# A change to a kernel

A Trainium2 kernel in raw Bass. Each change is traced through the code before it is run; then its result is given, and at the end why.

## The inputs

The reference program's inputs, by name, type and shape:

~~~text
L0_attn_x: float32 [4, 512, 256]
L0_attn_Wq: float32 [256, 256]
L0_attn_Wk: float32 [256, 256]
L0_attn_Wv: float32 [256, 256]
L0_attn_Wo: float32 [256, 256]
L0_ffn_gate_w: float32 [16, 256]
L0_ffn_expert_gate_up: float32 [16, 352, 256]
L0_ffn_expert_down: float32 [16, 256, 176]
L0_ffn_shared_gate_up: float32 [1408, 256]
L0_ffn_shared_down: float32 [256, 704]
L0_ffn_shared_gate_vec: float32 [1, 256]
~~~

## The kernel

This version passes the check below. Parts that the changes do not touch are left out, as marked.

~~~python
import math
from contextlib import ExitStack
import concourse.bass as bass
from concourse import mybir
P = 128
B, S, D = 4, 512, 256
H, DH = 16, 16
TB = S // P
NT = B * TB
KT = D // P
E, K, I, SI = 16, 4, 176, 704
EPS = 1e-5
SLOTS = 6
SR = SLOTS * DH
MR = 3
QR = SR + MR
OCT = 8
# ... lines 18 to 21 left out
FHALF = SI % P
LCOLS = KT * 2 * I + D
SCOLS = LCOLS + D
WCOLS = SCOLS + LCOLS
PAGES = (B * S * K - E) // P + E
TWO_ONES = 1.0 + 0x3F80 / 2 ** 23
ORDER_S = [0, B - 1, 1, 2]
XROW = D + E + 1
# ... lines 30 to 36 left out
COUNTED = ("cst", "cst16", "before", "pages", "fresh", "place", "ends", "delta", "idx")
# ... lines 38 to 52 left out
BF16 = mybir.dt.bfloat16
SLOTS_OF = {0: (0, 0, 0, 1, 2, 1), 1: (1, 2, 0, 0, 0, 1)}
MAXU = [(0, 0, 8, 4), (1, 0, 4, 2), (1, 4, 4, 2)] + [(i, h, 2, 1) for i in (2, 3) for h in range(0, OCT, 2)]
# ... lines 56 to 62 stand in the diff
def second_half(item):
    return item[0] in ("score", "pv", "copy", "norm") and item[1] >= QUAD // 2 or item == ("turn1", 1)
def users_of(item):
    return A_USERS.get(item[0]) or M_USERS.get(item[0]) or P_USERS.get(item[0], "")
def apart(eng):
    eng.nop(nofuse=True)
ORDER = [
# ... lines 70 to 80 left out
    ("pv", 0, 1), ("mput", 2), ("score", 1, 0), ("score", 1, 1), ("v", 0), ("add",), ("pv", 0, 2), ("score", 1, 2),
    ("high", 2), ("copy", 0), ("max", 1, 7), ("split", 2), ("high", 3), ("pv", 0, 3), ("score", 1, 3), ("max", 1, 8),
    ("v", 1), ("mid", 2), ("mput", 3), ("pv", 1, 0), ("score", 1, 4), ("xn2",), ("max", 1, 9), ("max", 1, 10),
# ... lines 84 to 109 stand in the diff
    ("score", 2, 3), ("max", 0, 4), ("max", 0, 5), ("max", 0, 6), ("pv", 2, 0), ("max", 0, 7), ("score", 2, 4),
    ("max", 0, 8), ("pv", 2, 1), ("score", 2, 5), ("max", 0, 9), ("max", 0, 10), ("score", 3, 0), ("score", 3, 1),
    ("msplit", 0), ("pv", 2, 2), ("pv", 2, 3), ("score", 3, 2), ("copy", 2), ("score", 3, 3), ("max", 1, 0),
# ... lines 113 to 131 left out
        self.items, self.start, self.past = items, start, past
        n = {k: 0 for k in ("a", "aA", "aD", "p", "pA", "pD")}
        self.index, self.upto, self.order = {}, {}, {"a": [], "p": []}
        for item in items:
# ... lines 136 to 153 left out
A_RING, P_RING = 3, 1
def segments():
    start, out = FREE, []
    past = None
    for items in [P_ORDER, AP_ORDER] + [ORDER] * (B - 2) + [AM_ORDER, T_ORDER]:
        seg = past = Segment(items, start, past)
# ... lines 160 to 166 stand in the diff
        def sem(name):
            return ctx.enter_context(nc.semaphore(name))
        a_ps = ctx.enter_context(nc.psum_tensor("a_ps", [P, A_RING, 2, 512], F32))
# ... lines 170 to 174 left out
        xrow = t["xrow"]
        wo_hi, wo_lo, gw_hi, gw_lo = t["wo_hi"], t["wo_lo"], t["gw_hi"], t["gw_lo"]
        causal = sb("causal", [P, P], BF16)
        rope = sb("rope", [P, 2, S])
        wqkv_hi = sb("wqkv_hi", [P, KT, 3 * D], F32R)
        wqkv_lo = sb("wqkv_lo", [P, KT, 3 * D], F32R)
        assert t["choice_base"] + t["choice_bytes"] <= nc.sbuf_base
        probs = sb("probs", [P, 4, 1024])
        QT = sb("QT", [P, 2, H, S], BF16)
        KTt = sb("KTt", [P, 2, H, S], BF16)
# ... lines 185 to 187 left out
        xn = sb("xn", [P, 2, D])
        xT_hi = sb("xT_hi", [P, KT, S], F32R)
        xT_lo = sb("xT_lo", [P, KT, S], F32R)
        rot = sb("rot", [P, 2, S])
        assert nc.sbuf_base <= t["chosen_base"]
        rest = sb("rest", [P, 2, S])
        parts = sb("parts", [P, 2, 3, S], BF16)
# ... lines 195 to 199 left out
        att = sb("att", [P, S])
        rsum = sb("rsum", [P, 2, TB, QUAD])
        attn = sb("attn", [P, TB, P])
        stats = sb("stats", [P, NT, 6])
        mv = sb("mv", [P, NT, 2])
        rs = sb("rs", [P, NT])
        neg = sb("neg", [P, NT])
        shift = sb("shift", [P, NT])
# ... lines 208 to 211 left out
        mrs = sb("mrs", [P, TB])
        mshift = sb("mshift", [P, TB])
# ... lines 214 to 231 stand in the diff
        var_ready = sem("var_ready")
        root_step = sem("root_step")
        root_ready = sem("root_ready")
        mstep = sem("mstep")
        mvar_ready = sem("mvar_ready")
        scale_step = sem("scale_step")
# ... lines 238 to 241 left out
        zeros_set = sem("zeros_set")
        ids_in_sem = sem("ids_in_sem")
        mix_ready = sem("mix_ready")
        xn_ready = sem("xn_ready")
        a_ready = sem("a_ready")
        a_act = sem("a_act")
        a_dve = sem("a_dve")
# ... lines 249 to 251 left out
        roped = sem("roped")
        high_ready = sem("high_ready")
        rest_ready = sem("rest_ready")
        mid_ready = sem("mid_ready")
        low_ready = sem("low_ready")
        put_in = [sem(f"put_in{i}") for i in range(2)]
# ... lines 258 to 267 left out
        ws_qkv = staged[:, 0:KT * 3 * D].rearrange("p (k n) -> p k n", k=KT)
        ws_wo = staged[:, KT * 3 * D:KT * 4 * D].rearrange("p (k n) -> p k n", k=KT)
        ws_gw = staged[:, KT * 4 * D:KT * (4 * D + P)].rearrange("p (k n) -> p k n", k=KT)
# ... lines 271 to 277 left out
        def wait_act(eng, seg, item):
            eng.wait_ge(act_used[ring_of(seg, item)], seg.used("A", item))
        def wait_dve(eng, seg, item):
            eng.wait_ge(dve_used[ring_of(seg, item)], seg.used("D", item))
        def unit(seg, item):
            ring, n = seg.index[item]
            return (seg.start[ring] + n) % (A_RING if ring == "a" else P_RING)
        def wait_unit(eng, seg, item):
# ... lines 286 to 291 stand in the diff
                    eng.dma_start(to[s + SLOTS * (c % 2):SR:2 * SLOTS, p % 2], parts[:, c % 2, part]).then_inc(put_in[c % 2], 16)
        def run(eng, emit):
            for n, seg in enumerate(segments()):
# ... lines 295 to 300 stand in the diff
            return ap.rearrange("p (h d) -> p h d", d=DH)
# ... lines 302 to 314 stand in the diff
                rows = slice(j * ZPAGES * P, min(PAGES, (j + 1) * ZPAGES) * P)
                half = t["acc"][1 + j // 4]
                tiles = slice(j % 4 * ZACC * P, min(NT + 1, (j % 4 + 1) * ZACC) * P)
                for to, n in ((t["xs"][rows, :], XROW), (half[tiles, :], D)):
                    count = to.shape[0] // P
                    sp.dma_start(to.rearrange("(n p) d -> p n d", p=P),
                                 zeros[:, 0:n].unsqueeze(1).to_broadcast([P, count, n])).then_inc(t["xs_zeroed"], 16)
            def emit(seg, item, a, p, m):
                kind = item[0]
                if kind == "mturn":
                    g = item[1]
                    sp.wait_ge(a_act, seg.at("aA", item))
                    for part in range(MR):
                        sp.dma_start(QT[SR + part:SR + part + 1, a % 2, g * OCT:(g + 1) * OCT, :],
                                     nT[part * OCT:(part + 1) * OCT, :]).then_inc(nrows_in[g], 16)
                    if a == 0 and g == 0:
                        sp.wait_ge(zeros_set, 3)
                        sp.dma_start(t["acc"][0][NT * P:, :], zeros[:, 0:D]).then_inc(t["xs_zeroed"], 16)
                    zero(2 * a + g)
                elif kind == "hput":
                    c = item[1]
                    sp.wait_ge(high_ready, p * 4 + c + 1)
                    if p >= 2:
                        sp.wait_ge(a_ready, seg.at("a", ("score", QUAD - 1, len(SCU) - 1)))
                    lay(sp, c, p, 0)
                elif kind == "mput":
                    c = item[1]
                    sp.wait_ge(mid_ready, p * 4 + c + 1)
                    lay(sp, c, p, 1)
                    sp.wait_ge(low_ready, p * 4 + c + 1)
                    lay(sp, c, p, 2)
                elif kind == "consts":
                    sp.wait_ge(v_moved, B)
                    for j in range(1, SH):
                        sp.dma_start(t["raw_w"][:, j - 1], wsh_in[j]).then_inc(t["raw_in"][j], 16)
                    sp.wait_ge(a_dve, seg.past.at("aD", ("lturn",)))
                    sp.dma_start(t["cst"][:], cst_in).then_inc(t["cst_in"], 16)
                    sp.dma_start(t["cst16"][:], cst16_in).then_inc(t["cst_in"], 16)
# ... lines 353 to 355 left out
        def _(pool):
            def scales(n):
                c = slice(n * TB, (n + 1) * TB)
                pool.wait_ge(var_ready, n + 1)
                pool.tensor_scalar(rs[:, c], mv[:, c, 1], EPS, None, ALU.add).then_inc(scale_step, 1)
                pool.tensor_scalar(neg[:, c], mv[:, c, 0], -1.0, None, ALU.mult).then_inc(scale_step, 1)
                pool.wait_ge(scale_step, 2 * n + 1)
                pool.tensor_tensor(rs[:, c], rs[:, c], power[:, 0:TB], ALU.pow).then_inc(root_step, 1)
                pool.wait_ge(root_step, n + 1)
                pool.wait_ge(scale_step, 2 * n + 2)
                pool.tensor_tensor(shift[:, c], neg[:, c], rs[:, c], ALU.mult).then_inc(root_ready, 1)
# ... lines 367 to 369 left out
            pool.memset(zeros[:], 0.0).then_inc(zeros_set, 1)
# ... lines 371 to 378 left out
            pool.memset(V[:, :, :, DH:2 * DH], 1.0).then_inc(ones_set, 1)
            pool.wait_ge(ones_set, 1)
# ... lines 381 to 404 stand in the diff
                    pool.tensor_scalar(mrs[:], mmv[:, :, 1], EPS, None, ALU.add).then_inc(mscale_step, 1)
                    pool.tensor_scalar(mneg[:], mmv[:, :, 0], -1.0, None, ALU.mult).then_inc(mscale_step, 1)
                    pool.wait_ge(mscale_step, 2 * n - 1)
                    pool.tensor_tensor(mrs[:], mrs[:], power[:, 0:TB], ALU.pow).then_inc(mroot_step, 1)
                    pool.wait_ge(mroot_step, n)
                    pool.wait_ge(mscale_step, 2 * n)
                    pool.tensor_tensor(mshift[:], mneg[:], mrs[:], ALU.mult).then_inc(mroot_ready, 1)
                elif kind == "score":
                    q, u = item[1:]
                    j, h0, nh = SCU[u]
                    pool.wait_ge(a_act, seg.at("aA", item))
                    w = S - j * P
                    pr = probs[:, (q * len(SCU) + u) % 4, 0:nh * w].rearrange("p (h n) -> p h n", h=nh)[:, :, 0:P]
                    pool.affine_select(out=pr, in_=pr, pattern=[[0, nh], [1, P]], compare_op=ALU.is_ge,
                                       fill=0.0, base=0, channel_multiplier=-1).then_inc(masked, 1)
                elif kind == "zero":
                    pool.memset(t["count"][:], 0.0).then_inc(t["count_zeroed"], 1)
            run(pool, emit)
# ... lines 423 to 430 stand in the diff
                if kind == "xn" and p:
                    s = item[1]
                    if s == 0:
                        act.wait_ge(root_ready, p + 1)
# ... lines 435 to 446 stand in the diff
                        ins = nc.scalar.activation(mix[:, s, :], mix[:, s, :], ACT.Identity, bias=mshift[:, s:s + 1],
                                                   scale=mrs[:, s:s + 1])
                    ins.then_inc(mix_scaled, 1)
                elif kind == "xn2":
                    act.wait_ge(mroot_ready, m * 2 + 2)
                    for s in range(TB):
                        row = m * TB + s
                        ins = nc.scalar.activation(xrow[:, row, 0:D], x_all[:, row, :], ACT.Identity,
                                                   bias=mshift[:, s:s + 1], scale=mrs[:, s:s + 1])
                    ins.then_inc(mix_ready, 1)
                elif kind == "turn":
                    wait_unit(act, seg, item)
                    cols = slice(item[1] * P, (item[1] + 1) * P)
# ... lines 460 to 466 left out
                                   ).then_inc(act_used[ring_of(seg, item)], 1)
                elif kind == "high":
# ... lines 469 to 485 stand in the diff
                elif kind == "mturn":
                    wait_unit(act, seg, item)
# ... lines 488 to 491 left out
                    nc.scalar.copy(nT[:], a16[0:MR * OCT, unit(seg, item), 0:S]).then_inc(a_act, 1)
                elif kind == "score":
# ... lines 494 to 506 left out
                    nc.scalar.activation(dst, src, ACT.Exp, scale=float(DH) ** -0.5).then_inc(a_act, 1)
                elif kind == "copy":
                    n = item[1]
                    act.wait_ge(pv_done, (a * QUAD + n + 1) * TB)
                    if n % 2 == 0 and a * QUAD + n:
                        wait_unit(act, seg.past if n else seg, ("norm", (n - 1) % QUAD))
                    elif n % 2:
                        wait_unit(act, seg, ("norm", n - 1))
                    nc.scalar.copy(att[:], att_ps[:]).then_inc(att_copied, 1)
                elif kind == "turn1":
                    wait_unit(act, seg, item)
                    nc.scalar.copy(attT_hi[:, item[1], :], a_ps[:, unit(seg, item), 0, :]).then_inc(a_act, 1)
# ... lines 519 to 522 left out
                elif kind == "turn2":
                    wait_unit(act, seg, item)
                    nc.scalar.copy(x2T_hi[:], a_ps[:, unit(seg, item)]).then_inc(a_act, 1)
                elif kind == "logit":
                    wait_unit(act, seg, item)
                    nc.scalar.copy(logT[:], a_ps[:, unit(seg, item), 0, :]).then_inc(a_act, 1)
# ... lines 529 to 531 left out
        @block.vector
        def _(dve):
            x_all = t["x"]
# ... lines 535 to 541 stand in the diff
                dve.wait_ge(stat_step, n + 1)
                for i in tiles:
# ... lines 544 to 552 stand in the diff
                    ins = nc.vector.bn_stats(mstats[:, s, :], rows[:, s, :])
                ins.then_inc(mstep, 1)
                dve.wait_ge(mstep, before + 1)
# ... lines 556 to 558 left out
            def emit(seg, item, a, p, m):
                kind = item[0]
                if kind == "xn":
                    s = item[1]
# ... lines 563 to 576 stand in the diff
                    cols = slice(s * P, (s + 1) * P)
                    nc.vector.tensor_tensor(xT_lo[:, :, cols], place(seg, item)[:, 0:KT * P].rearrange(
                        "p (k n) -> p k n", k=KT), xT_hi[:, :, cols].bitcast(F32), ALU.subtract
                                            ).then_inc(dve_used[ring_of(seg, item)], 1)
                elif kind == "blk":
# ... lines 582 to 584 left out
                    if c % 2 == 0 and n:
                        dve.wait_ge(low_ready, n)
                    ps = place(seg, item)
                    nc.vector.tensor_tensor(rot[:, c % 2], ps, rope[:, 0], ALU.mult)
                    nc.vector.tensor_tensor(rest[:, 1 - c % 2], ps, rope[:, 1], ALU.mult
                                            ).then_inc(dve_used[ring_of(seg, item)], 1)
                elif kind == "split":
# ... lines 592 to 605 stand in the diff
                    i, h0, nh, hb = MAXU[u]
                    src = a_ps[:, unit(seg, item), :, 0:hb * (i + 1) * P].rearrange("p b (h n) -> p b h n", h=hb)
                    h = g * OCT + h0
                    nc.vector.tensor_reduce(nmax[:, i, h:h + nh].rearrange("p (b h) -> p b h", h=hb), src,
                                            AX.X, ALU.max, negate=True).then_inc(a_dve, 1)
                elif kind == "msplit":
# ... lines 612 to 614 left out
                    dve.wait_ge(a_dve, seg.at("aD", ("max", g, len(MAXU) - 1)))
                    nc.vector.tensor_copy(nparts[:, :, g, 0, :], nmax[:, :, o]).then_inc(nparts_step, 1)
                    dve.wait_ge(nparts_step, base + 1)
                    nc.vector.tensor_tensor(nrest[:, :, o], nmax[:, :, o], nparts[:, :, g, 0, :],
                                            ALU.subtract).then_inc(nparts_step, 1)
# ... lines 620 to 622 left out
                    nc.vector.tensor_tensor(nparts[:, :, g, 2, :], nrest[:, :, o], nparts[:, :, g, 1, :],
                                            ALU.subtract).then_inc(nparts_ready, 1)
                elif kind == "norm":
                    n = item[1]
                    wait_unit(dve, seg, item)
                    if n % 2 == 0 and a * QUAD + n:
                        wait_unit(dve, seg.past if n else seg, ("turn1", 0 if n else 1))
# ... lines 630 to 670 left out
        def _(pe):
            pe.wait_ge(pool_const, 6)
            def take(seg, item):
                ring, n = seg.index[item]
                size = A_RING if ring == "a" else P_RING
                used = {"A": a_act if ring == "a" else p_act, "D": a_dve if ring == "a" else p_dve}
                first, n = (seg, n - size) if n >= size else (seg.past, n - size)
                if first and first.order[ring]:
                    old = first.order[ring][n]
                    for who in users_of(old):
                        pe.wait_ge(used[who], first.at(ring + who, old))
                return unit(seg, item)
            def emit(seg, item, a, p, m):
                kind = item[0]
                if kind == "turn":
                    s = item[1]
                    pe.wait_ge(xn_ready, p * TB + s + 1)
# ... lines 688 to 702 stand in the diff
                    for k in range(KT):
                        ins = products(nc, to, (wqkv_hi[:, k, cols], wqkv_lo[:, k, cols]),
                                       (xT_hi[:, k, :], xT_lo[:, k, :]), k == 0, k == KT - 1)
                    ins.then_inc(ready[ring_of(seg, item)], 1)
                elif kind == "v":
                    s = item[1]
# ... lines 709 to 715 stand in the diff
                    for k in range(KT):
                        ins = products(nc, to[:, 0:D], (xT_hi[:, k, rows], xT_lo[:, k, rows]),
                                       (wqkv_hi[:, k, 2 * D:3 * D], wqkv_lo[:, k, 2 * D:3 * D]), k == 0, k == KT - 1)
# ... lines 719 to 730 stand in the diff
                    for n in range(nh):
                        h = g * OCT + h0 + n
# ... lines 733 to 740 left out
                    ins.then_inc(a_ready, 1)
                elif kind == "mturn":
# ... lines 743 to 748 left out
                    ins.then_inc(a_ready, 1)
                elif kind == "score":
# ... lines 751 to 756 stand in the diff
                    for n in range(nh):
                        h = q * QUAD + h0 + n
# ... lines 759 to 761 left out
                    ins.then_inc(a_ready, 1)
# ... lines 763 to 794 left out
                elif kind == "wo":
                    pe.wait_ge(a_dve, seg.at("aD", ("turn1", 1)))
                    r = take(seg, item)
                    for s in range(TB):
                        cols = slice(s * P, (s + 1) * P)
# ... lines 800 to 831 left out
def products(nc, out, left, right, first, last):
    for i, (l, r) in enumerate(((0, 0), (0, 1), (1, 0))):
        ins = nc.tensor.matmul(out, left[l], right[r], start=first and i == 0, stop=last and i == 2)
    return ins
# ... lines 836 to 847 left out
def route(nc, dve, t, link, part):
    logit, xrow = t["logit"], t["xrow"]
    eprob, prob, count, more, same, crest, comb, mask16, top, big = (t[k] for k in ROUTED)
# ... lines 851 to 868 left out
        ins = nc.vector.max(top[:, i, :], prob[:, i, :])
# ... lines 870 to 889 left out
def combination(nc, t, link, part):
    xrow = t["xrow"]
# ... lines 892 to 901 left out
def ranks(nc, pe, t, to, part):
    o = PARTS[part]
    n = o.stop - o.start
    cst16, mask16 = t["cst16"], t["mask16"]
# ... lines 906 to 910 left out
        ins = nc.tensor.matmul(to[:, (i + 1) * E:(n + 1) * E].rearrange("p (n e) -> p n e", e=E),
                               cst16[:, 1, :],
                               mask16[:, o.start + i, :].unsqueeze(1).to_broadcast([P, n - i, E]),
                               start=False, stop=i == n - 1, skip_group_check=True)
    ins.then_inc(t["rank_ready"], 1)
def filled(nc, dve, t, link, part, counts):
    cst, cmp, pages = t["cst"], t["cmp"], t["pages"]
# ... lines 918 to 923 left out
    cmp, before = t["cmp"], t["before"]
# ... lines 925 to 931 left out
        ins = nc.vector.max(top[:, i, :], key[:, i, :])
    link(ins)
    nc.vector.tensor_scalar(idx[:, o, :], top[:, o, 0:K], -1.0, None, ALU.add).then_inc(t["idx_ready"], 1)
def first_slots(nc, dve, t, link, rank0):
    cst, cmp, before, pages, rank = (t[k] for k in ("cst", "cmp", "before", "pages", "rank"))
# ... lines 937 to 957 left out
    where = delta[:, 0, :].unsqueeze(1).to_broadcast([P, n, E])
# ... lines 959 to 962 left out
def ffn_block(nc, t, wsh_in, wex_in, out):
    with ExitStack() as ctx:
        def sb(name, shape, dt=F32):
            return ctx.enter_context(nc.sbuf_tensor(name, shape, dt))
        def sem(name):
            return ctx.enter_context(nc.semaphore(name))
        def pb(name, shape):
            return ctx.enter_context(nc.psum_tensor(name, shape, F32))
# ... lines 971 to 975 left out
        x_all, xrow, ident, ident16, logit = t["x"], t["xrow"], t["ident"], t["ident16"], t["logit"]
        rank_read, idx_ready = t["rank_read"], t["idx_ready"]
        xs, acc = t["xs"], t["acc"]
        ctx.enter_context(nc.sbuf_tensor("choice", [P, t["choice_bytes"]], mybir.dt.uint8))
# ... lines 980 to 991 left out
        ctx.enter_context(nc.sbuf_tensor("w_rest", [P, w_top - nc.sbuf_base], mybir.dt.uint8))
# ... lines 993 to 1001 left out
        at = t["row_base"]
        xin = nc.alloc_sbuf_tensor_at("xin", [P, XIN, XROW], F32, offset=at)
        at += -(-XIN * XROW * 4 // 32) * 32
        xT_hi = nc.alloc_sbuf_tensor_at("rxT_hi", [P, 2, KT, P], F32R, offset=at)
        xT_lo = nc.alloc_sbuf_tensor_at("rxT_lo", [P, 2, KT, P], F32R, offset=at + 2 * D * 4)
        assert at + 4 * D * 4 <= t["row_base"] + NT * XROW * 4
        late = sb("late", [P, 3, TB, E])
        assert nc.sbuf_base == t["chosen_base"]
        ctx.enter_context(nc.sbuf_tensor("chosen", [P, t["chosen_bytes"]], mybir.dt.uint8))
# ... lines 1011 to 1020 left out
        ctx.enter_context(nc.sbuf_tensor("counted", [P, t["counted_bytes"]], mybir.dt.uint8))
        cst, before, pages, fresh, place, ends, delta, idx = (t[k] for k in COUNTED if k != "cst16")
# ... lines 1023 to 1034 left out
        mv = sb("ymv", [P, NT, 2])
        rs = sb("yrs", [P, NT])
        shift = sb("yshift", [P, NT])
# ... lines 1038 to 1620 left out
        def _(pe):
# ... lines 1622 to 1630 left out
            for s in range(TB):
                cols = slice(s * P, (s + 1) * P)
# ... lines 1633 to 1636 left out
            def gate_up(n):
# ... lines 1638 to 1642 left out
                for half, ps in ((0, gate_ps), (1, up_ps))[0:1 if j == SH - 1 else 2]:
                    for c in range(KT):
                        cols = slice((half * KT + c) * P, (half * KT + c + 1) * P)
# ... lines 1646 to 1657 left out
            for n in range(NSTEP):
# ... lines 1659 to 1697 left out
                for s in range(TB):
                    cols = slice(s * P, (s + 1) * P)
# ... lines 1700 to 1711 left out
            for p in range(PAGES + 2):
# ... lines 1713 to 1737 left out
                if 0 <= q < PAGES:
# ... lines 1739 to 1741 left out
                    else:
                        pe.wait_ge(y_copied, B)
                    to = y_ps[:, q % 2 * 2, :]
# ... lines 1745 to 1760 left out
            for a in (1, 2, 0):
                pe.wait_ge(total_in[a], 16)
                for i in range(PARTS[1].start, PARTS[1].stop):
# ... lines 1764 to 1770 stand in the diff
        t = {"x": sb("x_all", [P, NT, D]), "ident": sb("ident", [P, P]), "ident16": sb("ident16", [P, P], BF16),
             "logit": sb("logit", [P, NT, GC]), "row_base": nc.sbuf_base, "xrow": sb("xrow", [P, NT, XROW]),
             "raw0": sb("raw0", [P, GU + D]), "w_base": nc.sbuf_base}
        for name, cols in (("attT", S), ("wo", D), ("gw", P)):
# ... lines 1775 to 1800 left out
            t[base + "_bytes"] = at - t[base + "_base"]
        t["links"] = 0
# ... lines 1803 to 1809 stand in the diff
    import numpy as np
    import concourse.bacc as bacc
# ... lines 1812 to 1814 left out
    x = tiles_of_rows(np.asarray(L0_attn_x).reshape(B * S, D), NT)
    def by_pairs(w):
# ... lines 1817 to 1822 stand in the diff
    gw[:, E:GC] = np.asarray(L0_ffn_shared_gate_vec).T
    gw = tiles_of_rows(gw, KT)
# ... lines 1825 to 1831 stand in the diff
    wsh = []
    for part in range(2):
# ... lines 1834 to 1837 left out
    wsh = np.ascontiguousarray(np.concatenate(wsh, axis=2))
    gate_up = np.asarray(L0_ffn_expert_gate_up).transpose(0, 2, 1)
    down = np.asarray(L0_ffn_expert_down).transpose(0, 2, 1)
    wex = np.zeros((E, P, SCOLS), np.float32)
# ... lines 1842 to 1846 left out
    ids = np.arange((NT + 1) * P, dtype=np.int32).reshape(NT + 1, P).T
    ids = np.ascontiguousarray(ids)
    cst = np.zeros((P, 2 * E + 1 + E * E), np.float32)
# ... lines 1850 to 1852 left out
    cst[:, E] = np.arange(P)
    cst16 = np.stack([np.triu(np.ones((P, P), np.float32), 1), np.ones((P, P), np.float32)], axis=1)
# ... lines 1855 to 1861 stand in the diff
    out = nc.dram_tensor("out_dram", (P, NT, D), F32, kind="ExternalOutput").ap()
    build(nc, out=out, **args)
# ... lines 1864 to 1866 left out
~~~

## The check

Each version is built for the chip and then run in the instruction-level simulator with its race detector on. The run must end, and the outputs must be finite and agree with the reference within bounds. A version can fail by a data race, a semaphore race, a deadlock, NaN or inf, wrong values, a read of memory that it has not written, or a refusal by the build. The simulator fills memory that was never written with NaN and refuses most reads of bytes that still belong to an earlier tile. The race detector takes semaphore waits and drains, with what follows from them, as order. Queue order serves between TensorE's matmuls and transposes, except in the row-tile case below; on another engine it does not order a compute instruction's write after an earlier compute instruction's read, whatever the distance. It also counts as data races, when nothing orders them, two engines on one PSUM bank and 32-partition quadrant, reads included; two matmuls from different row tiles of one tiling mode into one bank and quadrant; and two Pool instructions in which different Q7 cores both read or both write the same 16 partitions, the cores being counted from each operand's start partition. A wait on an engine's compute instruction covers its earlier compute instructions. Most reads of SBUF or PSUM bytes last written under another tensor's name are refused, padding included.

## Change 1, to the kernel above

~~~diff
--- before.py
+++ after.py
@@ -56,7 +56,7 @@
 SCU = [(0, 0, 2), (0, 2, 2), (1, 0, 2), (1, 2, 2), (2, 0, 4), (3, 0, 4)]
 SC_LAST = [1, 3, 4, 5]
 A_USERS = {"max": "D", "mturn": "A", "score": "A", "norm": "D", "turn1": "AD"}
-P_USERS = {"turn": "AD", "blk": "D", "v": "A"}
+P_USERS = {"turn": "AD", "blk": "D", "pair": "D", "v": "A"}
 M_USERS = {"wo": "A", "turn2": "AD", "logit": "A", "lturn": "D"}
 P_KINDS = {"xn", "turn", "blk", "v", "rot", "high", "split", "mid", "hput", "mput"}
 M_KINDS = {"wo", "stat", "mscale", "add", "xn2", "turn2", "logit", "lturn"}
@@ -84,26 +84,27 @@
     ("score", 1, 5), ("mid", 3), ("pv", 1, 1), ("v", 2), ("split", 3), ("msplit", 1), ("pv", 1, 2), ("norm", 0),
     ("turn2",), ("copy", 1), ("pv", 1, 3), ("mturn", 1), ("v", 3), ("norm", 1), ("logit",), ("turn1", 0), ("lturn",),
 ]
+P_ORDER = [
+    ("low", 0), ("xn", 0), ("xn", 1), ("xn", 2), ("xn", 3), ("turn", 0), ("turn", 1), ("turn", 2), ("turn", 3),
+    ("low", 1), ("next",), ("low", 2), ("pair", 0), ("low", 3), ("pair", 1), ("rot", 0), ("high", 0), ("hput", 0), ("rot", 1), ("split", 0),
+    ("mid", 0), ("mput", 0), ("high", 1), ("hput", 1), ("split", 1), ("mid", 1), ("mput", 1), ("pair", 2), ("pair", 3), ("low", 4),
+    ("v", 0), ("v", 1), ("v", 2), ("v", 3),
+]
 AP_ORDER = [
-    ("hput", 0), ("xn", 0), ("xn", 1), ("turn", 0), ("xn", 2), ("hput", 1), ("turn", 1), ("xn", 3), ("turn", 2),
-    ("rot", 0), ("turn", 3), ("blk", 0), ("max", 0, 0), ("max", 0, 1), ("high", 0), ("blk", 1), ("vmove",),
-    ("max", 0, 2), ("max", 0, 3), ("high", 1), ("max", 0, 4), ("max", 0, 5), ("max", 0, 6), ("v", 0), ("max", 0, 7),
-    ("max", 0, 8), ("rot", 1), ("max", 0, 9), ("max", 0, 10), ("mput", 0), ("mid", 0), ("split", 0), ("msplit", 0),
-    ("max", 1, 0), ("split", 1), ("max", 1, 1), ("mturn", 0), ("blk", 2), ("mid", 1), ("max", 1, 2), ("score", 0, 0),
-    ("score", 0, 1), ("mput", 1), ("blk", 3), ("score", 0, 2), ("score", 0, 3), ("max", 1, 3), ("rot", 2),
-    ("pv", 0, 0), ("score", 0, 4), ("max", 1, 4), ("pv", 0, 1), ("score", 0, 5), ("max", 1, 5), ("rot", 3),
-    ("score", 1, 0), ("high", 2), ("max", 1, 6), ("max", 1, 7), ("score", 1, 1), ("max", 1, 8), ("pv", 0, 2),
-    ("high", 3), ("pv", 0, 3), ("score", 1, 2), ("v", 1), ("mid", 2), ("score", 1, 3), ("copy", 0), ("hput", 2),
-    ("split", 2), ("hput", 3), ("mid", 3), ("split", 3), ("max", 1, 9), ("v", 2), ("mput", 2), ("max", 1, 10),
-    ("score", 1, 4), ("msplit", 1), ("mput", 3), ("pv", 1, 0), ("pv", 1, 1), ("score", 1, 5), ("norm", 0),
-    ("mturn", 1), ("pv", 1, 2), ("pv", 1, 3), ("copy", 1), ("v", 3), ("norm", 1), ("turn1", 0),
-]
-P_ORDER = [
-    ("xn", 0), ("xn", 1), ("hput", 0), ("mput", 0), ("hput", 1), ("xn", 2), ("xn", 3), ("turn", 0), ("rot", 0),
-    ("turn", 1), ("turn", 2), ("turn", 3), ("blk", 0), ("high", 0), ("mput", 1), ("rot", 1), ("high", 1), ("mid", 0),
-    ("mid", 1), ("blk", 1), ("v", 0), ("rot", 2), ("high", 2), ("split", 0), ("hput", 2), ("hput", 3), ("rot", 3),
-    ("split", 1), ("blk", 2), ("blk", 3), ("v", 1), ("mid", 2), ("split", 2), ("mput", 2), ("mput", 3), ("v", 2),
-    ("split", 3), ("v", 3), ("high", 3), ("mid", 3),
+    ("late", "rot", 2), ("late", "high", 2), ("late", "hput", 2), ("xn", 0), ("max", 0, 0), ("late", "split", 2),
+    ("late", "rot", 3), ("xn", 1), ("max", 0, 1), ("late", "high", 3), ("late", "hput", 3), ("turn", 0),
+    ("late", "mid", 2), ("late", "mput", 2), ("late", "split", 3), ("max", 0, 2), ("late", "mid", 3),
+    ("late", "mput", 3), ("max", 0, 3), ("turn", 1), ("xn", 2), ("max", 0, 4), ("max", 0, 5), ("xn", 3), ("turn", 2),
+    ("max", 0, 6), ("max", 0, 7), ("turn", 3), ("max", 0, 8), ("max", 0, 9), ("max", 0, 10), ("msplit", 0),
+    ("max", 1, 0), ("blk", 0), ("mturn", 0), ("vmove",), ("max", 1, 1), ("blk", 1), ("max", 1, 2), ("rot", 0),
+    ("high", 0), ("v", 0), ("split", 0), ("score", 0, 0), ("rot", 1), ("score", 0, 1), ("hput", 0), ("mid", 0),
+    ("high", 1), ("max", 1, 3), ("score", 0, 2), ("mput", 0), ("split", 1), ("score", 0, 3), ("hput", 1), ("mid", 1),
+    ("max", 1, 4), ("pv", 0, 0), ("score", 0, 4), ("mput", 1), ("max", 1, 5), ("pv", 0, 1), ("score", 0, 5), ("blk", 2),
+    ("max", 1, 6), ("score", 1, 0), ("max", 1, 7), ("blk", 3), ("score", 1, 1), ("rot", 2), ("pv", 0, 2), ("max", 1, 8),
+    ("pv", 0, 3), ("high", 2), ("score", 1, 2), ("v", 1), ("rot", 3), ("copy", 0), ("hput", 2), ("split", 2),
+    ("score", 1, 3), ("max", 1, 9), ("high", 3), ("mid", 2), ("max", 1, 10), ("hput", 3), ("split", 3), ("mput", 2),
+    ("score", 1, 4), ("msplit", 1), ("v", 2), ("mid", 3), ("mput", 3), ("pv", 1, 0), ("pv", 1, 1), ("score", 1, 5),
+    ("norm", 0), ("mturn", 1), ("pv", 1, 2), ("pv", 1, 3), ("copy", 1), ("v", 3), ("norm", 1), ("turn1", 0),
 ]
 AM_ORDER = [
     ("max", 0, 0), ("score", 2, 0), ("max", 0, 1), ("score", 2, 1), ("max", 0, 2), ("score", 2, 2), ("max", 0, 3),
@@ -160,7 +161,7 @@
         start = seg.after()
         out.append(seg)
     return out
-def attention_block(nc, t, x_in, wqkv_in, wo_in, gw_in, rope_in, ids_in, wsh_in, cst_in, cst16_in):
+def attention_block(nc, t, x_in, wqkv_in, wpair_in, wo_in, gw_in, rope_in, ids_in, wsh_in, cst_in, cst16_in):
     with ExitStack() as ctx:
         def sb(name, shape, dt=F32):
             return ctx.enter_context(nc.sbuf_tensor(name, shape, dt))
@@ -214,18 +215,36 @@
         power = sb("power", [P, NT])
         logT = sb("logT", [P, S])
         assert nc.sbuf_base <= t["counted_base"]
+        x2T_base = nc.sbuf_base
         x2T_hi = sb("x2T_hi", [P, KT, S], F32R)
         x2T_lo = sb("x2T_lo", [P, KT, S], F32R)
         assert t["counted_base"] + t["counted_bytes"] <= nc.sbuf_base
         zeros = sb("zeros", [P, XROW])
         ids = sb("ids", [P, NT + 1], mybir.dt.int32)
+        sin_signed = att
+        w0_hi = nc.alloc_sbuf_tensor_at("w0_hi", [P, 2, KT, 4, P], F32R, offset=t["row_base"])
+        w0_lo = nc.alloc_sbuf_tensor_at("w0_lo", [P, 2, KT, 4, P], F32R, offset=t["row_base"] + 2 * KT * 4 * P * 4)
+        assert 2 * 2 * KT * 4 * P <= NT * XROW
+        ws_pair = QT[:, 1].rearrange("p h s -> p (h s)").bitcast(F32)[:, 0:2 * KT * 4 * P].rearrange(
+            "p (g k w n) -> p g k w n", g=2, k=KT, w=4)
+        late_rot = nc.alloc_sbuf_tensor_at("late_rot", [P, 2, 2, S], F32, offset=t["w_base"])
+        late_parts = nc.alloc_sbuf_tensor_at("late_parts", [P, 2, 3, S], BF16, offset=x2T_base)
+        rots = [rot[:, 0], rot[:, 1], late_rot[:, 0, 0], late_rot[:, 0, 1]]
+        rests = [rest[:, 0], rest[:, 1], late_rot[:, 1, 0], late_rot[:, 1, 1]]
+        parted = [parts[:, 0], parts[:, 1], late_parts[:, 0], late_parts[:, 1]]
+        xns = [xn[:, 0, :], xn[:, 1, :], attn[:, 0:2, :].rearrange("p a n -> p (a n)"),
+               attn[:, 2:4, :].rearrange("p a n -> p (a n)")]
+        def own(p, c):
+            return c % 2 if p else c
+        def xn_at(p, s):
+            return xns[s % 2 if p else s]
         x_in_sem = [sem(f"x_in{c}") for c in range(B)]
         rope_in_sem = sem("rope_in_sem")
-        wqkv_in_sem = sem("wqkv_in_sem")
+        pair_in_sem = sem("pair_in_sem")
+        late_pair_in_sem = sem("late_pair_in_sem")
         mix_in_sem = sem("mix_in_sem")
         pool_const = sem("pool_const")
         ones_set = sem("ones_set")
-        late_ones_set = sem("late_ones_set")
         w_hi = sem("w_hi")
         w_lo = sem("w_lo")
         stat_step = sem("stat_step")
@@ -286,6 +305,13 @@
             ring = seg.index[item][0]
             eng.wait_ge(ready[ring], seg.at(ring, item))
         def lay(eng, c, p, part):
+            if p == 0:
+                to = KTt if c % 2 else QT
+                for s in range(SLOTS):
+                    if SLOTS_OF[c % 2][s] == part:
+                        eng.dma_start(to[s:SR:SLOTS, 0, c // 2 * OCT:(c // 2 + 1) * OCT], parted[c][:, part]
+                                      ).then_inc(put_in[c // 2], 16)
+                return
             to = KTt if c >= 2 else QT
             for s in range(SLOTS):
                 if SLOTS_OF[c // 2][s] == part:
@@ -295,6 +321,9 @@
                 p = n if n < B else None
                 m = n - 2 if n > 1 else None
                 for item in seg.items:
+                    if item[0] == "late":
+                        emit(seg.past, item[1:], None, 0, None)
+                        continue
                     a = n - 2 if second_half(item) else n - 1 if n > 0 else None
                     emit(seg, item, a, p, m)
         def heads(ap):
@@ -302,13 +331,17 @@
         @block.sync
         def _(sp):
             sp.dma_start(t["x"][:, 0:TB, :], x_in[:, 0:TB, :]).then_inc(x_in_sem[0], 16)
-            sp.dma_start(ws_qkv, wqkv_in).then_inc(wqkv_in_sem, 16)
-            sp.dma_start(rope[:], rope_in).then_inc(rope_in_sem, 16)
+            sp.dma_start(ws_pair[:, 0], wpair_in[:, 0]).then_inc(pair_in_sem, 16)
+            sp.dma_start(rope[:, 0], rope_in[:, 0, :]).then_inc(rope_in_sem, 16)
+            sp.dma_start(sin_signed[:], rope_in[:, 2, :]).then_inc(rope_in_sem, 16)
+            sp.dma_start(ws_pair[:, 1], wpair_in[:, 1]).then_inc(late_pair_in_sem, 16)
+            sp.dma_start(ws_qkv, wqkv_in).then_inc(mix_in_sem, 16)
+            sp.dma_start(ws_wo, wo_in).then_inc(mix_in_sem, 16)
+            sp.dma_start(ws_gw, gw_in).then_inc(mix_in_sem, 16)
+            sp.dma_start(rope[:, 1], rope_in[:, 1, :]).then_inc(x_in_sem[1], 16)
             for c in range(1, B):
                 sp.dma_start(t["x"][:, c * TB:(c + 1) * TB, :], x_in[:, c * TB:(c + 1) * TB, :]
                              ).then_inc(x_in_sem[c], 16)
-            sp.dma_start(ws_wo, wo_in).then_inc(mix_in_sem, 16)
-            sp.dma_start(ws_gw, gw_in).then_inc(mix_in_sem, 16)
             sp.dma_start(ids[:], ids_in).then_inc(ids_in_sem, 16)
             sp.dma_start(t["raw0"][:], wsh_in[0]).then_inc(t["raw0_in"], 16)
             def zero(j):
@@ -381,24 +414,33 @@
             pool.memset(KTt[SR:P, 0, :, :].rearrange("p h s -> p (h s)").bitcast(F32), TWO_ONES).then_inc(ones_set, 1)
             pool.wait_ge(ones_set, 2)
             scales(0)
-            pool.wait_ge(ids_in_sem, 16)
-            pool.wait_ge(zeros_set, 1)
-            pool.tensor_copy(zeros[:, XROW - 1:XROW].bitcast(mybir.dt.int32), ids[:, NT:NT + 1]).then_inc(zeros_set, 1)
-            pool.tensor_copy(xrow[:, :, XROW - 1].bitcast(mybir.dt.int32), ids[:, 0:NT]).then_inc(zeros_set, 1)
+            pool.wait_ge(root_ready, 1)
+            pool.memset(KTt[SR:P, 1, :, :].rearrange("p h s -> p (h s)").bitcast(F32), TWO_ONES).then_inc(ones_set, 1)
+            pool.wait_ge(ones_set, 3)
+            def numbers():
+                pool.wait_ge(ids_in_sem, 16)
+                pool.wait_ge(zeros_set, 1)
+                pool.tensor_copy(zeros[:, XROW - 1:XROW].bitcast(mybir.dt.int32), ids[:, NT:NT + 1]).then_inc(zeros_set, 1)
+                pool.tensor_copy(xrow[:, :, XROW - 1].bitcast(mybir.dt.int32), ids[:, 0:NT]).then_inc(zeros_set, 1)
             def emit(seg, item, a, p, m):
                 kind = item[0]
                 if kind == "rot":
                     c = item[1]
-                    wait_dve(pool, seg, ("blk", c | 1))
-                    to = rot[:, c % 2]
-                    pool.tensor_tensor(to, to, rest[:, c % 2], ALU.add if c % 2 else ALU.subtract).then_inc(roped, 1)
-                    if c == 3 and p + 1 < B:
+                    wait_dve(pool, seg, ("blk", c | 1) if p else ("pair", c))
+                    to = rots[own(p, c)]
+                    pool.tensor_tensor(to, to, rests[own(p, c)], ALU.add if c % 2 or not p else ALU.subtract
+                                       ).then_inc(roped, 1)
+                    if c == 3 and p == 0:
+                        numbers()
+                    elif c == 3 and p + 1 < B:
                         scales(p + 1)
                 elif kind == "mid":
                     c = item[1]
+                    to = parted[own(p, c)]
                     pool.wait_ge(mid_ready, p * 4 + c + 1)
-                    pool.tensor_tensor(parts[:, c % 2, 2], rest[:, c % 2], parts[:, c % 2, 1],
-                                       ALU.subtract).then_inc(low_ready, 1)
+                    pool.tensor_tensor(to[:, 2], rests[own(p, c)], to[:, 1], ALU.subtract).then_inc(low_ready, 1)
+                elif kind == "next":
+                    scales(1)
                 elif kind in ("stat", "add"):
                     n = m * 2 + (kind == "add") + 1
                     pool.wait_ge(mvar_ready, n)
@@ -423,8 +465,8 @@
         @block.scalar
         def _(act):
             act.nop(nofuse=True).then_inc(a_act, 1)
-            act.wait_ge(wqkv_in_sem, 16)
-            nc.scalar.copy(wqkv_hi[:], ws_qkv).then_inc(w_hi, 1)
+            act.wait_ge(pair_in_sem, 16)
+            nc.scalar.copy(w0_hi[:, 0], ws_pair[:, 0]).then_inc(w_hi, 1)
             x_all = t["x"]
             def emit(seg, item, a, p, m):
                 kind = item[0]
@@ -435,12 +477,12 @@
                     if s >= 2:
                         wait_unit(act, seg, ("turn", s - 2))
                     row = p * TB + s
-                    nc.scalar.activation(xn[:, s % 2, :], x_all[:, row, :], ACT.Identity, bias=shift[:, row:row + 1],
+                    nc.scalar.activation(xn_at(p, s), x_all[:, row, :], ACT.Identity, bias=shift[:, row:row + 1],
                                          scale=rs[:, row:row + 1]).then_inc(xn_ready, 1)
                 elif kind == "mid":
                     c = item[1]
                     act.wait_ge(rest_ready, p * 4 + c + 1)
-                    nc.scalar.copy(parts[:, c % 2, 1], rest[:, c % 2]).then_inc(mid_ready, 1)
+                    nc.scalar.copy(parted[own(p, c)][:, 1], rests[own(p, c)]).then_inc(mid_ready, 1)
                 elif kind == "mscale":
                     act.wait_ge(mroot_ready, m * 2 + 1)
                     for s in range(TB):
@@ -469,17 +511,21 @@
                     c = item[1]
                     n = p * 4 + c
                     act.wait_ge(roped, n + 1)
-                    if n >= 2:
+                    if p:
                         act.wait_ge(put_in[c % 2], 16 * SLOTS * (n // 2))
-                    nc.scalar.copy(parts[:, c % 2, 0], rot[:, c % 2]).then_inc(high_ready, 1)
-                    if a is None and c == 3:
-                        act.wait_ge(mix_in_sem, 32)
-                        nc.scalar.copy(wo_hi[:], ws_wo).then_inc(w_hi, 1)
-                        nc.scalar.copy(gw_hi[:], ws_gw).then_inc(w_hi, 1)
+                    nc.scalar.copy(parted[own(p, c)][:, 0], rots[own(p, c)]).then_inc(high_ready, 1)
+                elif kind == "low" and item[1] == 1:
+                    act.wait_ge(late_pair_in_sem, 16)
+                    nc.scalar.copy(w0_hi[:, 1], ws_pair[:, 1]).then_inc(w_hi, 1)
+                elif kind == "low" and item[1] == 2:
+                    act.wait_ge(mix_in_sem, 48)
+                    nc.scalar.copy(wqkv_hi[:], ws_qkv).then_inc(w_hi, 1)
+                    nc.scalar.copy(wo_hi[:], ws_wo).then_inc(w_hi, 1)
+                    nc.scalar.copy(gw_hi[:], ws_gw).then_inc(w_hi, 1)
                 elif kind == "vmove":
                     if a == 0:
-                        act.wait_ge(w_lo, 3)
-                        act.wait_ge(ones_set, 2)
+                        act.wait_ge(w_lo, 6)
+                        act.wait_ge(ones_set, 3)
                     else:
                         act.wait_ge(pv_done, a * QUAD * TB)
                     nc.scalar.copy(V[:, :, :, 0:DH], Vn[:]).then_inc(v_moved, 1)
@@ -535,7 +581,7 @@
             dve.nop(nofuse=True).then_inc(a_dve, 1)
             def statistics(n):
                 tiles = range(n * TB, (n + 1) * TB)
-                dve.wait_ge(x_in_sem[n], 16)
+                dve.wait_ge(x_in_sem[n], 32 if n == 1 else 16)
                 for i in tiles:
                     ins = nc.vector.bn_stats(stats[:, i, :], x_all[:, i, :])
                 ins.then_inc(stat_step, 1)
@@ -544,9 +590,7 @@
                     ins = nc.vector.bn_aggr(mv[:, i, :], stats[:, i, :])
                 ins.then_inc(var_ready, 1)
             def weights_low(lo, staging, hi):
-                nc.vector.tensor_tensor(lo[:], staging, hi[:].bitcast(F32), ALU.subtract).then_inc(w_lo, 1)
-            nc.vector.memset(KTt[SR:P, 1, :, :].rearrange("p h s -> p (h s)").bitcast(F32), TWO_ONES
-                             ).then_inc(late_ones_set, 1)
+                nc.vector.tensor_tensor(lo, staging, hi.bitcast(F32), ALU.subtract).then_inc(w_lo, 1)
             statistics(0)
             def moments(rows, before):
                 for s in range(TB):
@@ -563,14 +607,30 @@
                     if a is None:
                         if s == 0:
                             dve.wait_ge(root_step, 1)
-                        if s >= 2:
-                            wait_unit(dve, seg, ("turn", s - 2))
-                        nc.vector.tensor_scalar(xn[:, s % 2, :], x_all[:, s, :], mv[:, s, 0:1], rs[:, s:s + 1],
+                        nc.vector.tensor_scalar(xn_at(0, s), x_all[:, s, :], mv[:, s, 0:1], rs[:, s:s + 1],
                                                 ALU.subtract, ALU.mult).then_inc(xn_ready, 1)
-                    if a is None and s == 1:
-                        dve.wait_ge(w_hi, 1)
-                        weights_low(wqkv_lo, ws_qkv, wqkv_hi)
-                        dve.wait_ge(rope_in_sem, 16)
+                elif kind == "low":
+                    n = item[1]
+                    if n < 2:
+                        dve.wait_ge(w_hi, n + 1)
+                        weights_low(w0_lo[:, n], ws_pair[:, n], w0_hi[:, n])
+                    elif n == 2:
+                        dve.wait_ge(w_hi, 5)
+                        weights_low(wo_lo[:], ws_wo, wo_hi[:])
+                        weights_low(gw_lo[:], ws_gw, gw_hi[:])
+                    else:
+                        cols = slice(2 * D, 3 * D) if n == 3 else slice(0, 2 * D)
+                        weights_low(wqkv_lo[:, :, cols], ws_qkv[:, :, cols], wqkv_hi[:, :, cols])
+                elif kind == "next":
+                    statistics(1)
+                elif kind == "pair":
+                    c = item[1]
+                    if c == 0:
+                        dve.wait_ge(rope_in_sem, 32)
+                    wait_unit(dve, seg, item)
+                    ps = a_ps[:, unit(seg, item)]
+                    nc.vector.tensor_tensor(rots[c], ps[:, 0, :], rope[:, 0], ALU.mult)
+                    nc.vector.tensor_tensor(rests[c], ps[:, 1, :], sin_signed[:], ALU.mult).then_inc(a_dve, 1)
                 elif kind == "turn":
                     s = item[1]
                     wait_act(dve, seg, item)
@@ -592,14 +652,10 @@
                     c = item[1]
                     n = p * 4 + c
                     dve.wait_ge(high_ready, n + 1)
-                    nc.vector.tensor_tensor(rest[:, c % 2], rot[:, c % 2], parts[:, c % 2, 0],
-                                            ALU.subtract).then_inc(rest_ready, 1)
-                    if c == 1 and p + 1 < B:
+                    b = own(p, c)
+                    nc.vector.tensor_tensor(rests[b], rots[b], parted[b][:, 0], ALU.subtract).then_inc(rest_ready, 1)
+                    if c == 1 and p and p + 1 < B:
                         statistics(p + 1)
-                    if a is None and c == 3:
-                        dve.wait_ge(w_hi, 3)
-                        weights_low(wo_lo, ws_wo, wo_hi)
-                        weights_low(gw_lo, ws_gw, gw_hi)
                 elif kind == "max":
                     g, u = item[1:]
                     wait_unit(dve, seg, item)
@@ -688,15 +744,27 @@
                     take(seg, item)
                     to = place(seg, item)
                     for k in range(KT):
-                        ins = nc.tensor.transpose(to[:, k * P:(k + 1) * P], xn[:, s % 2, k * P:(k + 1) * P],
+                        ins = nc.tensor.transpose(to[:, k * P:(k + 1) * P], xn_at(p, s)[:, k * P:(k + 1) * P],
                                                   ident[:])
                     ins.then_inc(ready[ring_of(seg, item)], 1)
+                elif kind == "pair":
+                    c = item[1]
+                    wait_act(pe, seg, ("turn", TB - 1))
+                    wait_dve(pe, seg, ("turn", TB - 1))
+                    pe.wait_ge(w_lo, c // 2 + 1)
+                    r = take(seg, item)
+                    for swapped in range(2):
+                        for k in range(KT):
+                            w = c % 2 * 2 + swapped
+                            ins = products(nc, a_ps[:, r, swapped, :], (w0_hi[:, c // 2, k, w], w0_lo[:, c // 2, k, w]),
+                                           (xT_hi[:, k, :], xT_lo[:, k, :]), k == 0, k == KT - 1)
+                    ins.then_inc(a_ready, 1)
                 elif kind == "blk":
                     c = item[1]
                     wait_act(pe, seg, ("turn", TB - 1))
                     wait_dve(pe, seg, ("turn", TB - 1))
-                    if a is None:
-                        pe.wait_ge(w_lo, 1)
+                    if p == 1 and c == 0:
+                        pe.wait_ge(w_lo, 6)
                     take(seg, item)
                     to = place(seg, item)
                     cols = slice(c * P, (c + 1) * P)
@@ -709,7 +777,7 @@
                     wait_act(pe, seg, ("turn", s))
                     wait_dve(pe, seg, ("turn", s))
                     if a is None:
-                        pe.wait_ge(w_lo, 1)
+                        pe.wait_ge(w_lo, 5)
                     take(seg, item)
                     to = place(seg, item)
                     rows = slice(s * P, (s + 1) * P)
@@ -719,12 +787,11 @@
                     ins.then_inc(ready[ring_of(seg, item)], 1)
                 elif kind == "max":
                     g, u = item[1:]
-                    if g == 0 and u == 0:
+                    if u == 0 and a == 0:
+                        pe.wait_ge(put_in[g], 16 * SLOTS * 2)
+                    elif u == 0 and g == 0:
                         for i in range(2):
                             pe.wait_ge(put_in[i], 16 * SLOTS * 2 * (a + 1))
-                        pe.wait_ge(ones_set, 2)
-                        pe.wait_ge(late_ones_set, 1)
-                        pe.wait_ge(w_lo, 3)
                     r = take(seg, item)
                     i, h0, nh, hb = MAXU[u]
                     w = (i + 1) * P
@@ -751,6 +818,9 @@
                     q, u = item[1:]
                     if u == 0:
                         pe.wait_ge(nrows_in[q * QUAD // OCT], (a + 1) * 16 * MR)
+                        if a == 0 and q == 0:
+                            pe.wait_ge(ones_set, 3)
+                            pe.wait_ge(w_lo, 6)
                     r = take(seg, item)
                     j, h0, nh = SCU[u]
                     w = S - j * P
@@ -1764,7 +1834,7 @@
                     ins = identity(i, a, a == 1 and i % 2 == 0)
                     if a == 0 and i % 2:
                         ins.then_inc(pe_summed, 1)
-def build(nc, x, wqkv, wo, gw, rope, ids, wsh, wex, cst, cst16, out):
+def build(nc, x, wqkv, wpair, wo, gw, rope, ids, wsh, wex, cst, cst16, out):
     with ExitStack() as ctx:
         def sb(name, shape, dt=F32):
             return ctx.enter_context(nc.sbuf_tensor(name, shape, dt))
@@ -1803,7 +1873,7 @@
         for name in ("centred", "exp_ready", "sig_ready", "mask_ready", "step_done", "cst_in", "rank_ready", "rank_read",
                      "idx_ready", "count_zeroed", "out_stored"):
             t[name] = ctx.enter_context(nc.semaphore(name))
-        attention_block(nc, t, x, wqkv, wo, gw, rope, ids, wsh, cst, cst16)
+        attention_block(nc, t, x, wqkv, wpair, wo, gw, rope, ids, wsh, cst, cst16)
         ffn_block(nc, t, wsh, wex, out)
 def kernel(L0_attn_x, L0_attn_Wq, L0_attn_Wk, L0_attn_Wv, L0_attn_Wo, L0_ffn_gate_w, L0_ffn_expert_gate_up,
            L0_ffn_expert_down, L0_ffn_shared_gate_up, L0_ffn_shared_down, L0_ffn_shared_gate_vec):
@@ -1817,6 +1887,11 @@
         return w.reshape(D, H, DH // 2, 2).transpose(0, 3, 2, 1).reshape(D, D)
     wqkv = tiles_of_rows(np.concatenate([by_pairs(np.asarray(L0_attn_Wq).T), by_pairs(np.asarray(L0_attn_Wk).T),
                                          np.asarray(L0_attn_Wv).T], axis=1), KT)
+    def by_groups(w):
+        w = w.reshape(D, 2, OCT, DH // 2, 2).transpose(0, 1, 3, 4, 2)
+        return np.stack([w, w[:, :, :, ::-1]], axis=2).reshape(D, 2, 2, P)
+    wpair = np.concatenate([by_groups(np.asarray(L0_attn_Wq).T), by_groups(np.asarray(L0_attn_Wk).T)], axis=2)
+    wpair = np.ascontiguousarray(wpair.reshape(KT, P, 2, 4, P).transpose(1, 2, 0, 3, 4))
     wo = tiles_of_rows(np.asarray(L0_attn_Wo).T, KT)
     gw = np.zeros((D, P), np.float32)
     gw[:, 0:E] = np.asarray(L0_ffn_gate_w).T
@@ -1825,7 +1900,9 @@
     inv = np.float32(10000.0) ** (-np.arange(0, DH, 2, dtype=np.float32) / np.float32(DH))
     angle = np.arange(S, dtype=np.float32)[:, None] * inv[None, :]
     rope = np.stack([np.cos(angle), np.sin(angle)]).transpose(2, 0, 1)
-    rope = np.ascontiguousarray(np.repeat(rope, H, axis=0)).astype(np.float32)
+    rope = np.repeat(rope, H, axis=0)
+    signed = np.where(np.arange(P) // OCT % 2 == 0, -1.0, 1.0).astype(np.float32)[:, None] * rope[:, 1]
+    rope = np.ascontiguousarray(np.concatenate([rope, signed[:, None]], axis=1)).astype(np.float32)
     sg = np.asarray(L0_ffn_shared_gate_up).reshape(2, SI, D)
     fill = np.zeros((P, D), np.float32)
     full = SI - FHALF
@@ -1855,7 +1932,7 @@
     cst16 = np.ascontiguousarray(cst16).astype(np.dtype("bfloat16"))
     nc = bacc.Bacc("TRN2", target_bir_lowering=False, num_devices=1)
     arrays, args = {}, {}
-    for name, a in (("x", x), ("wqkv", wqkv), ("wo", wo), ("gw", gw), ("rope", rope), ("ids", ids), ("wsh", wsh), ("wex", wex),
+    for name, a in (("x", x), ("wqkv", wqkv), ("wpair", wpair), ("wo", wo), ("gw", gw), ("rope", rope), ("ids", ids), ("wsh", wsh), ("wex", wex),
                     ("cst", cst), ("cst16", cst16)):
         arrays[f"in_{name}_dram"] = a
         args[name] = nc.dram_tensor(f"in_{name}_dram", a.shape, mybir.dt.from_np(a.dtype), kind="ExternalInput").ap()
~~~

### Trace

1. The diff in order.
- `P_USERS` gains `"pair": "D"`. `P_ORDER` and `AP_ORDER` are rewritten; the `late` items run segment 0's chunks 2 and 3 inside segment 1.
- New input `wpair`. Aliases: `w0_hi`/`w0_lo` on the `xrow` bytes, `ws_pair` on `QT[:, 1]`, `late_rot` at `w_base`, `late_parts` at `x2T_base`, `sin_signed` = `att`, `xns[2:4]` on `attn`.
- `lay` for p == 0 uses `put_in[c // 2]`. `run` dispatches `late` with `seg.past`, a = None, p = 0.
- SP loads are reordered: `mix_in_sem` totals 48, `x_in_sem[1]` 32, `rope_in_sem` 32.
- Pool: the memset of `KTt[SR:P, 1]` moves there (`ones_set` to 3), `numbers()` moves to rot 3, `scales(1)` to `next`.
- ACT and DVE: `low` items, `pair`, `statistics(1)` at `next`; `w_hi` totals 5, `w_lo` 6.
- PE: `pair`, new `w_lo` thresholds; the first `max` loses its `ones_set`, `late_ones_set` and `w_lo` waits, and `score` gains some.
- Host: `by_groups`, and a third `rope` plane.

2. Sizes of the aliases. `w0_hi` is 2*2*4*128 = 2048 fp32, 8192 B; with `w0_lo` 16384 B. `xrow` holds 16*273*4 = 17472 B, so the assert holds. `ws_pair` is 2048 fp32 in a 16384 B half of `QT`. `late_rot` is 8192 B; `attT` needs KT*S*4 = 4096 B each for hi and lo, 8192 B if they are laid first (that allocation is left out, though `attT` is first in its loop). `late_parts` is 6144 B inside the 8192 B of `x2T`.

3. Weight counters. ACT: group 0 makes `w_hi` 1, `low 1` makes 2, `low 2` makes 3, 4, 5. DVE waits `n + 1` for n = 0, 1 and 5 for `low 2`. DVE increments `w_lo`: 1, 2, then 3 and 4 (`wo`, `gw`), 5 (V columns), 6 (Q and K columns). `pair` waits `c // 2 + 1`, `v` waits 5, the first `blk` of p = 1 waits 6. Each threshold names the right write. The three staged loads share `mix_in_sem`, but the only wait is for the whole 48, so the Trainium skill's warning about several DMAs filling one count does not bite.

4. Do `x_in_sem[1]` and `rope` order the DVE? `32 if n == 1 else 16` needs both DMAs complete, and DVE reads `rope[:, 1]` only in `blk`, after `statistics(1)` on its own queue. `pair 0` waits 32 for `rope[:, 0]` and `sin_signed`. Closed.

5. The mathematics of `pair`. `by_groups` gives column i*16 + pair*8 + o, so `row // 16` is the frequency, as in `np.repeat(rope, H, axis=0)`. The sign is -1 where `row // 8` is even: even rows give x0 cos - x1 sin, odd rows x1 cos + x0 sin, so ADD for every c at p == 0 is right. `w = c % 2 * 2 + swapped` picks Q, Q swapped, K, K swapped. In `lay`, source row d*8 + o goes to partition s + 6*d, head c//2*8 + o; the old form put row i*16 + h at s + 6*pair + 12*i. These agree with d = 2*i + pair.

6. `pair` in PSUM. It writes `a_ps[:, r, 0]` and `[:, r, 1]`, one 2 KiB bank each, each group opened by its own start. DVE increments `a_dve` on its second read. In segment 0 the items are turns 0-3, pairs 0-3, v 0-3; with three units, pair 0 reuses turn 1's, pair 3 reuses pair 0's, v 0 pair 1's. `users_of("pair")` is "D", matching that increment. Is `pair` in ring a? The assignment is left out. `if first and first.order[ring]` fits a segment with an empty ring, but does not prove which; no contradiction is printed.

7. `put_in` by hand. At p = 0, c = 0 and 1 give `put_in[0]` 12 DMAs, 192; c = 2 and 3 give `put_in[1]` 192. `max` with a == 0 waits 16*6*2 = 192 on `put_in[g]`, exactly the octet it reads. At p = 1, high c = 0 (n = 4) waits 192 on `put_in[0]`, which covers both `parts` halves; c = 1 (n = 5) waits 192 on `put_in[1]`, the late chunks. Does c = 1 miss the readers of `parts[:, 1]`? Those were c = 1 on `put_in[0]`, already waited by ACT at c = 0. c = 2 (n = 6) waits 288, reached after p = 1's c = 0. For a = 1 the PE waits 384 on both. No later chunk can fill an earlier threshold, since its put follows ACT's wait.

8. Reuse of aliased bytes.
- `numbers()` overwrites `w0` bytes through `xrow`; Pool first waits `("pair", 3)` on DVE, which waited for PE's last read of `w0`.
- `QT[:, 1]` is overwritten by p = 1 puts, after `high`, after `roped`, after `blk`, which waits `w_lo` 6.
- `rot`/`rest` at p = 1: `blk 0` has n = 4 and `dve.wait_ge(low_ready, n)`, past all four p = 0 mids. That also frees `late_rot` before `turn1` writes `attT`.
- `late_parts`: ACT's 192 on `put_in[1]` precedes `turn2`.
- `att`: ACT's first `copy` follows `pv`, which follows PE reuse of the pair units, hence DVE's reads.
- `attn`: `norm` comes after the p = 0 transposes through the same chain.

9. `xn` at p = 0 drops its wait on turn s - 2; four separate buffers make it unnecessary. p = 1 `xn 0` rewrites `xn[:, 0]` on ACT, which has already consumed every p = 0 turn.

10. Removed waits. The first `max` no longer waits for ones. It produces the negated maxima that later fill rows SR up, so it should need only the 96 data rows; its matmul operands are left out. `score` at a == 0, q == 0 waits `ones_set` 3 and `w_lo` 6 before any QR-row use. `vmove` also waits 6 and 3, ahead of ACT's first `probs` write. Where `staged` lies is left out.

11. Pool neighbours. The moved memset starts at partition 96, so its cores, counted from the operand's start, differ from those of full-width ops. `root_ready` 1 stands before it and `ones_set` 3 after it, so it is fenced on both sides. `zeros_set` reaches 3 in late rot 3; SP's wait for it is in `mturn 0`, later on every queue involved.

12. Deadlock. Segment 0: DVE `low 1` needs ACT after its turns; DVE `next` needs only loads; Pool `next` needs `var_ready` 2, then rot 0. Segment 1: DVE `max 0 0` needs the seg-0 puts, then late split 2 needs ACT's late high 2, which needs Pool rot 2 after pair 2. SP lays chunks 2 and 3 before `mturn 0`, and PE reaches `max 1 0` before its `mturn`. `blk 2` needs p = 1 mids 0 and 1; ACT's mid 1 stands ahead of `score 0 4` and waits only on DVE split 1, before `blk 2`. No cycle appears.

13. Counters across `late`: `roped`, `high_ready`, `rest_ready`, `mid_ready`, `low_ready` run c = 0, 1, then late 2, 3, then p = 1, in that order on each queue. `statistics` runs 0, 1 (`next`), 2, 3, and `scales` likewise, since the p guards remove the duplicates.

14. Weighing. No printed line leads to a failure. The riskiest new access is the `w0` weights under `xrow`, closed by `wait_dve(pool, seg, ("blk", c | 1) if p else ("pair", c))` before `numbers()`. What remains open is left-out code: the ring of `pair`, the place of `staged` and the order of `attT`. The forecast is a pass.

Verdict before the run: it passes the check (chance of passing: 79 in 100).

### Result

The version passed the check. It also gave the right result on a Trainium2 chip.

## Why change 1 passed

A near version failed with a data race:

~~~text
RaceCondition: Serialization hazard (Pool instruction with Q7 core 6 writing SBUF partitions 96-111 then Pool instruction with Q7 core 0 writing SBUF partitions 96-111): the earlier instruction is Pool instruction #18 and engine Pool is only synchronized with Pool instructions through #17 when the current instruction issues; two Q7 cores both reading, or both writing, the same 16 SBUF partitions at the same time can corrupt data and hang the Pool engine (seen on trn2 hardware). Make the Pool engine wait for the earlier instruction's completion before it issues the current one.
Earlier instruction:
[cut]
~~~

From that version to this one:

~~~diff
--- before.py
+++ after.py
@@ -415,5 +415,7 @@
             pool.wait_ge(ones_set, 2)
             scales(0)
+            pool.wait_ge(root_ready, 1)
             pool.memset(KTt[SR:P, 1, :, :].rearrange("p h s -> p (h s)").bitcast(F32), TWO_ONES).then_inc(ones_set, 1)
+            pool.wait_ge(ones_set, 3)
             def numbers():
                 pool.wait_ge(ids_in_sem, 16)
@@ -580,5 +582,5 @@
             def statistics(n):
                 tiles = range(n * TB, (n + 1) * TB)
-                dve.wait_ge(x_in_sem[n], 16)
+                dve.wait_ge(x_in_sem[n], 32 if n == 1 else 16)
                 for i in tiles:
                     ins = nc.vector.bn_stats(stats[:, i, :], x_all[:, i, :])
~~~

The easiest place to break is Pool's new `pool.memset(KTt[SR:P, 1, :, :]...)`. `SR` is 96, and by the settled rule the Q7 cores are counted from the operand's start partition, so core 0 writes partitions 96-111. The `tensor_tensor` that ends `scales(0)` writes `shift[:, c]` from partition 0, so there core 6 writes those 16 partitions. Queue order does not keep the two cores apart.

`pool.wait_ge(root_ready, 1)` holds the memset until that `tensor_tensor` has completed. `pool.wait_ge(ones_set, 3)` does the same between the memset and the next full-width Pool work, first `scales(1)`.

The near version lacked both lines, and also the `32 if n == 1 else 16` wait on DVE, which its message does not concern. Its message names core 6, then core 0, writing 96-111, with Pool synchronized only through #17 when #18 is the earlier instruction. #18 is likely that `shift` write: the `pow` before it is already covered by `pool.wait_ge(root_step, n + 1)`. The run therefore shows what the first wait prevents. A version lacking only the second was not run.

In the kernel before the change this memset stood on DVE, which has no Q7 cores, and the other half's memset had `ones_set` waits on both sides.

The trace in hindsight. Step 11 decided it: the start at partition 96 shifts the cores, "`root_ready` 1 stands before it and `ones_set` 3 after it". The near version's message confirms the first fence; the second was not run alone. Recounted: `w_hi` 5, `w_lo` 6, `put_in` 192, 288 and 384, `ones_set` 3 all agree with the code. Steps 2, 6, 8 and 10 rested in part on left-out lines: the place of `attT`, the ring of `pair`, the `n` in `blk`, the `max` operands and the place of `staged`. The pass shows that none of these broke the check.

To carry over. When a Pool instruction on a partial partition range is moved in next to full-width Pool instructions, count the Q7 cores from each operand's start partition, and look for a completion wait both before and after it.
